# A change to a kernel

A Trainium2 kernel in Tile for eight cores. Each change is traced through the code before it is run; then its result is given, and at the end why.

## The inputs

From the reference program:

~~~python
kernel_name = 'mk_decoder_preln_d1_seqx_r8_4354c8'
~~~

The reference program's inputs, by name, type and shape, before any split over the cores:

~~~text
x: bfloat16 [4, 256, 256]
ctx_1024: bfloat16 [4, 256, 128]
L0_attn_w_atten: bfloat16 [768, 256]
L0_attn_w_proj: bfloat16 [256, 256]
L0_xattn_Wq: bfloat16 [128, 128]
L0_xattn_bq: bfloat16 [128]
L0_xattn_Wk: bfloat16 [128, 128]
L0_xattn_bk: bfloat16 [128]
L0_ffn_W_up: bfloat16 [1024, 256]
L0_ffn_W_gate: bfloat16 [1024, 256]
L0_ffn_W_down: bfloat16 [256, 1024]
~~~

## The kernel

This version passes the check below.

~~~python
import numpy as np
import ml_dtypes
import concourse.bass as bass
from concourse import mybir
BF = mybir.dt.bfloat16
F32 = mybir.dt.float32
I16 = mybir.dt.int16
A = mybir.AluOpType
ACT = mybir.ActivationFunctionType
X = mybir.AxisListType.X
ET = mybir.EngineType
NEG = -1.0e30
def input_shard_spec():
    b = ("core_a", "core_b")
    return {"x": (b, None, None), "ctx_1024": (b, None, None)}
def _consts():
    p = np.arange(128)
    theta = 10000.0 ** (-(2.0 * (p % 8)) / 16.0)
    ang = theta[:, None] * np.arange(256)[None, :]
    rope = np.concatenate([np.cos(ang), np.sin(ang)], axis=1)
    mb = np.where(np.arange(129)[None, :] > 2 * (p % 64)[:, None] + 1, NEG, 0.0)
    pm = ((p // 8) % 4)[:, None] == np.arange(4)[None, :]
    b = ml_dtypes.bfloat16
    return mb.astype(b), rope.astype(b), pm.astype(np.float32)
def kernel(tc, ins, outs):
    nc = tc.nc
    out = outs[0]
    mb_np, rope_np, pm_np = _consts()
    mb_d = nc.inline_tensor(mb_np, name="k_mask")
    rope_d = nc.inline_tensor(rope_np, name="k_rope")
    pm_d = nc.inline_tensor(pm_np, name="k_parity")
    with (
        tc.sbuf_pool(name="sb", bufs=1) as sb,
        tc.psum_pool(name="psW", bufs=1) as psW,
        tc.psum_pool(name="psA", bufs=3) as psA,
        tc.psum_pool(name="psS", bufs=4) as psS,
        tc.manual_schedule(engines={ET.PE, ET.Activation, ET.DVE, ET.Pool, ET.SP}),
    ):
        def bank(name, shape, dt=F32):
            return psA.tile(shape, dt, name=name, tag="m")
        def sbank(name, shape, dt=F32):
            return psS.tile(shape, dt, name=name, tag="s")
        T = lambda name, shape, dt=BF: sb.tile(shape, dt, name=name)
        mm = nc.tensor.matmul
        trn = nc.tensor.transpose
        ts, tt, stt = nc.vector.tensor_scalar, nc.vector.tensor_tensor, nc.vector.scalar_tensor_tensor
        act = nc.scalar.activation
        vcopy, scopy, pcopy = nc.vector.tensor_copy, nc.scalar.copy, nc.gpsimd.tensor_copy
        x_sb = T("x_sb", [128, 2, 256])
        ctx = T("ctx", [128, 2, 128])
        wq = T("wq", [128, 128])
        wk = T("wk", [128, 128])
        wT = T("wT", [128, 2, 768])
        wpT = T("wpT", [128, 2, 256])
        rope_t = T("rope_t", [128, 512])
        bq = T("bq", [128, 1])
        pm = T("pm", [128, 4], F32)
        mb = T("mb", [128, 129])
        wp = T("wp", [128, 2, 256])
        wu = T("wu", [128, 2, 1024])
        wg = T("wg", [128, 2, 1024])
        wd = T("wd", [128, 8, 256])
        nc.sync.dma_start(out=x_sb[:], in_=ins["x"][0].rearrange("(a p) d -> p a d", p=128))
        nc.scalar.preload_act_table_set("natural_log_exp_and_others")
        nc.scalar.dma_start(out=ctx[:], in_=ins["ctx_1024"][0].rearrange("(a p) d -> p a d", p=128))
        nc.scalar.dma_start(out=wq[:], in_=ins["L0_xattn_Wq"][:, :])
        nc.scalar.dma_start(out=wk[:], in_=ins["L0_xattn_Wk"][:, :])
        nc.sync.dma_start_transpose(out=wT[:], in_=ins["L0_attn_w_atten"][:, :])
        nc.sync.dma_start_transpose(out=wpT[:], in_=ins["L0_attn_w_proj"][:, :])
        nc.sync.dma_start_transpose(out=wu[:], in_=ins["L0_ffn_W_up"][:, :])
        nc.sync.dma_start_transpose(out=wg[:], in_=ins["L0_ffn_W_gate"][:, :])
        nc.sync.dma_start_transpose(out=wd[:], in_=ins["L0_ffn_W_down"][:, :])
        wsrc = T("wsrc", [128, 512])
        eps = T("eps", [128, 1], F32)
        nc.vector.memset(wsrc[:], 0.0)
        nc.vector.memset(eps[:], 1e-5)
        ident = T("ident", [128, 128])
        nc.gpsimd.memset(ident[:], 0.0)
        nc.gpsimd.affine_select(out=ident[:], in_=ident[:], compare_op=A.not_equal, fill=1.0, base=0, pattern=[[-1, 128]], channel_multiplier=1)
        nc.gpsimd.dma_start(out=bq[:], in_=ins["L0_xattn_bq"].rearrange("(p o) -> p o", o=1))
        nc.gpsimd.dma_start(out=pm[:], in_=pm_d[:, :])
        nc.gpsimd.dma_start(out=rope_t[:], in_=rope_d[:, :])
        nc.gpsimd.dma_start(out=mb[:], in_=mb_d[:, :])
        nc.gpsimd.dma_start(out=wp[:], in_=ins["L0_attn_w_proj"].rearrange("(a p) d -> p a d", p=128))
        h_po = nc.gpsimd.snap(nc.gpsimd.partition_id() % 2)
        cosk, sink = rope_t[:, 0:256], rope_t[:, 256:512]
        ones = T("ones", [128, 128], F32)
        onec = T("onec", [128, 1])
        vx = T("vx", [128, 2, 16, 17])
        XA = T("XA", [128, 2, 256])
        XI = T("XI", [128, 2, 256])
        RM = T("RM", [128, 2, 256])
        msk = T("msk", [128, 128])
        sel = T("sel", [128, 64])
        ropq = T("ropq", [128, 2, 128])
        pcopy(sel[:], ident[:, bass.ds(h_po, 64, 2)])
        for i in range(2):
            pcopy(ropq[:, i, :], rope_t[:, i * 256 : i * 256 + 256][:, bass.ds(h_po, 128, 2)])
        pcopy(msk[:], mb[:, bass.ds(1 - h_po, 128)])
        nc.gpsimd.memset(vx[:, :, :, 16:17], 1.0)
        nc.gpsimd.memset(onec[:], 1.0)
        nc.gpsimd.memset(ones[:], 1.0)
        nc.gpsimd.memset(XI[:], 0.0)
        for i in range(2):
            pcopy(XI[:, i, 128 * i : 128 * i + 128], ident[:])
        wb = psW.tile([128, 512], F32, name="wb")
        def warm(n, w=512):
            for _ in range(n):
                mm(wb[:, 0:w], lhsT=wsrc[:, 0:128], rhs=wsrc[:, 0:w], start=True, stop=True)
        warm(3)
        h_pe = nc.tensor.snap(nc.tensor.partition_id() % 2)
        warm(4)
        st1 = T("st1", [128, 2, 6], F32)
        mv1 = T("mv1", [128, 2, 2], F32)
        rs1 = [T(f"rs1{i}", [128, 1], F32) for i in range(2)]
        xn = [T(f"xn{i}", [128, 256]) for i in range(2)]
        ctxT = T("ctxT", [128, 256], F32)
        g32 = T("g32", [128, 129], F32)
        t32 = T("t32", [128, 256], F32)
        xT = T("xT", [128, 2, 2, 128])
        for i in range(2):
            nc.vector.bn_stats(st1[:, i, :], x_sb[:, i, :])
            nc.vector.bn_aggr(mv1[:, i, :], st1[:, i, :])
            act(rs1[i][:], mv1[:, i, 1:2], ACT.Ln, bias=eps[:, 0:1])
            act(rs1[i][:], rs1[i][:], ACT.Exp, scale=-0.5)
        for i in range(2):
            ts(xn[i][:], x_sb[:, i, :], mv1[:, i, 0:1], rs1[i][:], op0=A.subtract, op1=A.mult)
        p_x = [bank(f"p_x{t}", [128, 2, 128], BF) for t in range(2)]
        p_ct = bank("p_ct", [128, 256], BF)
        def xtrans(t):
            for d in range(2):
                trn(p_x[t][:, d, :], xn[t][:, d * 128 : d * 128 + 128], ident[:])
        xtrans(0)
        for i in range(2):
            trn(p_ct[:, i * 128 : i * 128 + 128], ctx[:, i, :], ident[:])
        scopy(xT[:, 0], p_x[0][:])
        xtrans(1)
        vcopy(xT[:, 1], p_x[1][:])
        scopy(ctxT[:], p_ct[:])
        qp = bank("p_q", [128, 2, 128])
        for e in range(2):
            for d in range(2):
                mm(qp[:, e, :].rearrange("p (t q) -> p t q", t=2), lhsT=wT[:, d, e:256:2], rhs=xT[:, :, d, bass.ds(h_pe, 64, 2)], start=(d == 0), stop=(d == 1))
        kp = bank("p_k", [128, 2, 256])
        for e in range(2):
            for d in range(2):
                mm(kp[:, e, :].rearrange("p (t q) -> p t q", t=2), lhsT=wT[:, d, 256 + e : 512 : 2], rhs=xT[:, :, d, :], start=(d == 0), stop=(d == 1))
        qs = T("qs", [128, 2, 128])
        ks = T("ks", [128, 2, 256])
        scopy(qs[:], qp[:])
        p_g = bank("p_g", [128, 129])
        mm(p_g[:, 0:128], lhsT=wq[:], rhs=wk[:], start=True, stop=False, skip_group_check=True)
        mm(p_g[:, 128:129], lhsT=wk[:], rhs=bq[:], start=False, stop=True, skip_group_check=True)
        vcopy(g32[:], p_g[:])
        for e in range(2):
            scopy(ks[:, e, :], kp[:, e, :])
        vp = bank("p_v", [128, 2, 256])
        for t in range(2):
            for d in range(2):
                mm(vp[:, t, :], lhsT=xT[:, t, d, :], rhs=wT[:, d, 512:768], start=(d == 0), stop=(d == 1))
        p_t = bank("p_t", [128, 256])
        mm(p_t[:], lhsT=g32[:, 0:128], rhs=ctxT[:], start=True, stop=True)
        act(t32[:], p_t[:], ACT.Identity, bias=g32[:, 128:129])
        scopy(vx[:, :, :, 0:16], vp[:].rearrange("p t (h d) -> p t h d", d=16))
        qT = T("qT", [128, 2, 128])
        kT = T("kT", [128, 2, 256])
        qm = [T(f"qm{pr}", [128, 2, 2, 128]) for pr in range(2)]
        def rope(dst, src, c, s, n, nm):
            a, b = T("ra" + nm, [128, 2, n]), T("rb" + nm, [128, 2, n])
            tt(a[:], src[:], c.unsqueeze(1).to_broadcast([128, 2, n]), op=A.mult)
            tt(b[:], src[:], s.unsqueeze(1).to_broadcast([128, 2, n]), op=A.mult)
            tt(dst[:, 0, :], a[:, 0, :], b[:, 1, :], op=A.subtract)
            tt(dst[:, 1, :], a[:, 1, :], b[:, 0, :], op=A.add)
        def qmask(pr, a, eng):
            eng.tensor_scalar(qm[pr][:, :, a, :], qT[:], pm[:, 2 * pr + a : 2 * pr + a + 1], None, op0=A.mult)
        rope(qT, qs, ropq[:, 0, :], ropq[:, 1, :], 128, "q")
        for a in range(2):
            qmask(0, a, nc.vector)
            qmask(1, a, nc.gpsimd)
        rope(kT, ks, cosk, sink, 256, "k")
        idr = ident[:, 0:64].unsqueeze(1).to_broadcast([128, 2, 64])
        a2 = lambda ap: ap.rearrange("p (a q) -> p a q", a=2)
        def s_mask(s):
            mm(a2(s[:, 0:256])[:, :, 0:64], lhsT=msk[:], rhs=idr, start=True, stop=False, skip_group_check=True)
            mm(a2(s[:, 256:384]), lhsT=msk[:], rhs=idr, start=False, stop=False, skip_group_check=True)
        def s_qk(pr, js, ss):
            for e in range(2):
                for j, s in zip(js, ss):
                    r = slice(32 * j, 32 * j + 32)
                    mm(a2(s[:, 0:256]), lhsT=kT[r, e, 0:128], rhs=qm[pr][r, e, :, :], start=False, stop=False, skip_group_check=True)
            for e in range(2):
                for j, s in zip(js, ss):
                    r = slice(32 * j, 32 * j + 32)
                    mm(a2(s[:, 256:384]), lhsT=kT[r, e, 128:256], rhs=qm[pr][r, e, :, 64:128], start=False, stop=(e == 1), skip_group_check=True)
        PT = [[T(f"PT{pr}{j}", [128, 384]) for j in range(4)] for pr in range(2)]
        def s_exp(pr, j, s):
            act(PT[pr][j][:], s[:], ACT.Exp, scale=0.25)
        S0 = [sbank("s", [128, 384]) for _ in range(4)]
        for s in S0:
            s_mask(s)
        en = bank("p_en", [128, 2, 256])
        for i in range(2):
            mm(en[:, i, :], lhsT=t32[:, i * 128 : i * 128 + 128], rhs=ctxT[:], start=True, stop=True)
        nmx = T("nmx", [128, 2], F32)
        ea = T("ea", [128, 2, 256])
        es = T("es", [128, 2], F32)
        er = T("er", [128, 2], F32)
        nc.vector.tensor_reduce(nmx[:], en[:], axis=X, op=A.max, negate=True)
        s_qk(0, range(4), S0)
        s_exp(0, 0, S0[0])
        s_exp(0, 1, S0[1])
        for i in range(2):
            act(ea[:, i, :], en[:, i, :], ACT.Exp, bias=nmx[:, i : i + 1], accum_out=es[:, i : i + 1])
        p_xo = bank("p_xo", [128, 2, 128])
        for n in range(2):
            for t in range(2):
                mm(p_xo[:, n, t * 64 : t * 64 + 64], lhsT=x_sb[:, t, n * 128 : n * 128 + 128], rhs=sel[:], start=(n == 0 and t == 0), stop=(n == 1 and t == 1), skip_group_check=True)
        xoT = T("xoT", [128, 2, 128])
        vcopy(xoT[:], p_xo[:])
        asum = [T(f"asum{m}", [128, 1], F32) for m in range(3)]
        scl = [T(f"scl{m}", [128, 1], F32) for m in range(3)]
        inv = [T(f"inv{m}", [128, 1], F32) for m in range(3)]
        sgd = T("sgd", [128, 1], F32)
        wf = [
            lambda g: wu[:, :, g * 512 : g * 512 + 512],
            lambda g: wg[:, :, g * 512 : g * 512 + 512],
            lambda g: wd[:, g * 4 : g * 4 + 4, :],
        ]
        gsh = [[128, 2, 512], [128, 2, 512], [128, 4, 256]]
        aw = [T(f"aw{m}", [128, 2048]) for m in range(3)]
        tern = [[T(f"tn{m}{g}", gsh[m]) for g in range(2)] for m in range(3)]
        terni = [[T(f"ti{m}{g}", gsh[m], I16) for g in range(2)] for m in range(3)]
        def wabs(m):
            src = (wu, wg, wd)[m][:].rearrange("p a b -> p (a b)")
            for g in range(2):
                sl = slice(1024 * g, 1024 * g + 1024)
                ts(aw[m][:, sl].bitcast(I16), src[:, sl].bitcast(I16), 0x7FFF, None, op0=A.bitwise_and)
        def absum(m):
            p = bank(f"p_ab{m}", [128, 1])
            for b in range(16):
                mm(p[:], lhsT=aw[m][:, b * 128 : b * 128 + 128], rhs=onec[:], start=(b == 0), stop=(b == 15))
            return p
        def wtot(m):
            q = bank(f"p_sc{m}", [128, 1])
            mm(q[:], lhsT=ones[:], rhs=asum[m][:], start=True, stop=True)
            return q
        def wscale(m, q):
            ts(scl[m][:], q[:], 1.0 / 262144.0, 1e-8, op0=A.mult, op1=A.add)
            nc.vector.reciprocal(inv[m][:], scl[m][:])
        def tern1(m, g):
            ts(terni[m][g][:], wf[m](g), inv[m][:], -1.0, op0=A.mult, op1=A.max)
        def tern2(m, g):
            ts(tern[m][g][:], terni[m][g][:], 1.0, None, op0=A.min)
        def s1(g):
            ss = [sbank("s", [128, 384]) for _ in range(2)]
            for s in ss:
                s_mask(s)
            s_qk(1, (2 * g, 2 * g + 1), ss)
            return ss
        yp = None
        def av(pr, j):
            for a in range(2):
                h = 4 * j + 2 * pr + a
                mm(yp[:, h, :], lhsT=PT[pr][j][:, a * 128 : a * 128 + 128], rhs=vx[:, 0, h, :], start=(pr == 0 and j == 0 and a == 0), stop=False, skip_group_check=True)
            for a in range(2):
                h = 4 * j + 2 * pr + a
                mm(yp[64:128, h, :], lhsT=PT[pr][j][:, 256 + a * 64 : 320 + a * 64], rhs=vx[:, 1, h, :], start=False, stop=(pr == 1 and j == 3 and a == 1), skip_group_check=True)
        wabs(0)
        warm(1)
        pa0 = absum(0)
        vcopy(asum[0][:], pa0[:])
        wabs(1)
        ss = s1(0)
        s_exp(0, 2, S0[2])
        s_exp(0, 3, S0[3])
        s_exp(1, 0, ss[0])
        s_exp(1, 1, ss[1])
        q0 = wtot(0)
        wscale(0, q0)
        nc.vector.reciprocal(er[:], es[:])
        dg = T("dg", [128, 2, 128])
        for i in range(2):
            ts(dg[:, i, :], ident[:], er[:, i : i + 1], None, op0=A.mult)
        pat = bank("p_at", [128, 2, 256])
        for n in range(2):
            for m in range(2):
                mm(pat[:, n, m * 128 : m * 128 + 128], lhsT=ea[:, m, n * 128 : n * 128 + 128], rhs=dg[:, m, :], start=(n == 0 and m == 0), stop=(n == 1 and m == 1), skip_group_check=True)
        tern1(0, 0)
        vcopy(XA[:], pat[:])
        warm(1)
        ss = s1(1)
        s_exp(1, 2, ss[0])
        s_exp(1, 3, ss[1])
        p_m = bank("p_m", [128, 2, 256])
        for c in range(2):
            for n in range(2):
                mm(p_m[:, c, :], lhsT=wp[:, n, c * 128 : c * 128 + 128], rhs=XA[:, n, :], start=(n == 0), stop=(n == 1))
        yp = sbank("p_y", [128, 16, 17])
        vcopy(RM[:], p_m[:])
        av(0, 0)
        av(0, 1)
        accX = sbank("accX", [128, 256])
        accA = sbank("accA", [128, 256])
        for n in range(2):
            mm(accX[:], lhsT=xoT[:, n, :], rhs=XI[:, n, :], start=(n == 0), stop=False, skip_group_check=True)
        av(1, 0)
        for n in range(2):
            mm(accA[:], lhsT=xoT[:, n, :], rhs=XA[:, n, :], start=(n == 0), stop=False, skip_group_check=True)
        av(1, 1)
        av(0, 2)
        av(0, 3)
        yn = T("yn", [128, 256])
        yT = T("yT", [128, 2, 128])
        rl = T("rl", [128, 16], F32)
        def ynorm(c):
            hs = slice(c * 8, c * 8 + 8)
            nc.vector.reciprocal(rl[:, hs], yp[:, hs, 16])
            tt(yn[:, c * 128 : c * 128 + 128].rearrange("p (h d) -> p h d", d=16), yp[:, hs, 0:16], rl[:, hs].unsqueeze(2).to_broadcast([128, 8, 16]), op=A.mult)
        def ytrans(c):
            p = bank("p_yT", [128, 128], BF)
            trn(p[:], yn[:, c * 128 : c * 128 + 128], ident[:])
            vcopy(yT[:, c, :], p[:])
        def yproj(c):
            mm(accX[:], lhsT=yT[:, c, :], rhs=wpT[:, c, :], start=False, stop=(c == 1), skip_group_check=True)
            mm(accA[:], lhsT=yT[:, c, :], rhs=RM[:, c, :], start=False, stop=(c == 1), skip_group_check=True)
        tern2(0, 0)
        ynorm(0)
        warm(1)
        av(1, 2)
        ytrans(0)
        av(1, 3)
        ynorm(1)
        yproj(0)
        ytrans(1)
        yproj(1)
        pa1 = absum(1)
        def bn(src, nm):
            st = T("st" + nm, [128, 6], F32)
            mv = T("mv" + nm, [128, 2], F32)
            nc.vector.bn_stats(st[:], src)
            nc.vector.bn_aggr(mv[:], st[:])
            return mv
        def rstd(mv, nm):
            rs = T("rs" + nm, [128, 1], F32)
            act(rs[:], mv[:, 1:2], ACT.Ln, bias=eps[:, 0:1])
            act(rs[:], rs[:], ACT.Exp, scale=-0.5)
            return rs
        xAs = T("xAs", [128, 256], F32)
        mv2 = bn(accX[:], "2")
        scopy(xAs[:], accA[:])
        rs2 = rstd(mv2, "2")
        vcopy(asum[1][:], pa1[:])
        warm(1)
        q1 = wtot(1)
        tern1(0, 1)
        wscale(1, q1)
        x2p = T("x2p", [128, 256], F32)
        stt(x2p[:], xAs[:], rs2[:, 0:1], accX[:], op0=A.mult, op1=A.add)
        mv3 = bn(x2p[:], "3")
        rs3 = rstd(mv3, "3")
        tern2(0, 1)
        warm(3)
        x3 = T("x3", [128, 256])
        ts(x3[:], x2p[:], mv3[:, 0:1], rs3[:, 0:1], op0=A.subtract, op1=A.mult)
        p3 = bank("p_x3", [128, 2, 128], BF)
        for d in range(2):
            trn(p3[:, d, :], x3[:, d * 128 : d * 128 + 128], ident[:])
        x3T = T("x3T", [128, 2, 128])
        tern1(1, 0)
        vcopy(x3T[:], p3[:])
        tern2(1, 0)
        tern1(1, 1)
        tern2(1, 1)
        wabs(2)
        m2 = T("m2", [128, 1], F32)
        x2 = T("x2", [128, 256], F32)
        nc.gpsimd.tensor_tensor(m2[:], mv2[:, 0:1], rs2[:], op=A.mult)
        nc.gpsimd.tensor_scalar(x2[:], x2p[:], m2[:, 0:1], None, op0=A.subtract)
        hT = [T(f"hT{g}", [128, 4, 128]) for g in range(2)]
        sl_ = [T(f"silu{g}", [128, 4, 128]) for g in range(2)]
        ug = [[sbank(n, [128, 4, 128]) for n in ("up", "gp")] for g in range(2)]
        for g, k in [(0, 0), (1, 0), (0, 1), (1, 1)]:
            for e in range(4):
                for d in range(2):
                    mm(ug[g][k][:, e, :], lhsT=tern[k][g][:, d, e * 128 : e * 128 + 128], rhs=x3T[:, d, :], start=(d == 0), stop=(d == 1))
        pa2 = absum(2)
        vcopy(asum[2][:], pa2[:])
        q2 = wtot(2)
        wscale(2, q2)
        tt(sgd[:], scl[1][:], scl[2][:], op=A.mult)
        for g in range(2):
            act(sl_[g][:], ug[g][0][:], ACT.Silu, scale=scl[0][:])
        po = bank("p_o", [128, 256])
        for g in range(2):
            tt(hT[g][:], ug[g][1][:], sl_[g][:], op=A.mult)
            tern1(2, g)
            tern2(2, g)
        for e in range(8):
            mm(po[:], lhsT=hT[e // 4][:, e % 4, :], rhs=tern[2][e // 4][:, e % 4, :], start=(e == 0), stop=(e == 7))
        mine = T("mine", [128, 256])
        stt(mine[:], po[:], sgd[:, 0:1], x2[:], op0=A.mult, op1=A.add)
        every = T("every", [128, 8, 256])
        with tc.collective(replica_groups=[list(range(8))], shared_outs=[every[:]], sems=1) as cc:
            (recv,) = cc.sems
            cc.remote_dma_broadcast_einops(every[:], mine[:], remote_sem=recv, repeat="R p f -> S p R f")
            cc.wait_inc(recv, 16, acquire=[every[:]])
        ev = every[:].rearrange("p (b h) d -> p b (h d)", h=2)
        ov = out[:, :, :].rearrange("b (p h) d -> p b (h d)", h=2)
        nc.sync.dma_start(out=ov[0:64], in_=ev[0:64])
        nc.scalar.dma_start(out=ov[64:128], in_=ev[64:128])
~~~

## The check

Each version is built for the chip and then run in the instruction-level simulator with its race detector on. The run must end, and the outputs must be finite and agree with the reference within bounds. A version can fail by a data race, a semaphore race, a deadlock, NaN or inf, wrong values, a read of memory that it has not written, or a refusal by the build. The simulator fills memory that was never written with NaN and refuses most reads of bytes that still belong to an earlier tile. Tile gives a tile its slot at its first write; tiles of one tag take their slots in the order in which the code first writes them, while other ready work may be reordered; a deadlock over slots is found when the kernel is built.

## Change 1, to the kernel above

~~~diff
--- before.py
+++ after.py
@@ -12,7 +12,14 @@
 NEG = -1.0e30
 def input_shard_spec():
     b = ("core_a", "core_b")
-    return {"x": (b, None, None), "ctx_1024": (b, None, None)}
+    c = b + ("hbm",)
+    return {
+        "x": (b, None, None),
+        "ctx_1024": (b, None, None),
+        "L0_ffn_W_up": (c, None),
+        "L0_ffn_W_gate": (c, None),
+        "L0_ffn_W_down": (None, c),
+    }
 def _consts():
     p = np.arange(128)
     theta = 10000.0 ** (-(2.0 * (p % 8)) / 16.0)
@@ -57,35 +64,37 @@
         pm = T("pm", [128, 4], F32)
         mb = T("mb", [128, 129])
         wp = T("wp", [128, 2, 256])
-        wu = T("wu", [128, 2, 1024])
-        wg = T("wg", [128, 2, 1024])
-        wd = T("wd", [128, 8, 256])
+        ws = T("ws", [128, 3, 256])
         nc.sync.dma_start(out=x_sb[:], in_=ins["x"][0].rearrange("(a p) d -> p a d", p=128))
         nc.scalar.preload_act_table_set("natural_log_exp_and_others")
         nc.scalar.dma_start(out=ctx[:], in_=ins["ctx_1024"][0].rearrange("(a p) d -> p a d", p=128))
+        nc.scalar.dma_start(out=rope_t[:], in_=rope_d[:, :])
         nc.scalar.dma_start(out=wq[:], in_=ins["L0_xattn_Wq"][:, :])
-        nc.scalar.dma_start(out=wk[:], in_=ins["L0_xattn_Wk"][:, :])
         nc.sync.dma_start_transpose(out=wT[:], in_=ins["L0_attn_w_atten"][:, :])
         nc.sync.dma_start_transpose(out=wpT[:], in_=ins["L0_attn_w_proj"][:, :])
-        nc.sync.dma_start_transpose(out=wu[:], in_=ins["L0_ffn_W_up"][:, :])
-        nc.sync.dma_start_transpose(out=wg[:], in_=ins["L0_ffn_W_gate"][:, :])
-        nc.sync.dma_start_transpose(out=wd[:], in_=ins["L0_ffn_W_down"][:, :])
         wsrc = T("wsrc", [128, 512])
         eps = T("eps", [128, 1], F32)
         nc.vector.memset(wsrc[:], 0.0)
         nc.vector.memset(eps[:], 1e-5)
+        onec = T("onec", [128, 1])
+        ones = T("ones", [128, 128], F32)
+        part = T("part", [128, 4], F32)
+        nc.vector.memset(part[:], 0.0)
+        nc.vector.memset(onec[:], 1.0)
+        nc.vector.memset(ones[:], 1.0)
         ident = T("ident", [128, 128])
         nc.gpsimd.memset(ident[:], 0.0)
         nc.gpsimd.affine_select(out=ident[:], in_=ident[:], compare_op=A.not_equal, fill=1.0, base=0, pattern=[[-1, 128]], channel_multiplier=1)
+        nc.gpsimd.dma_start(out=ws[:, 0, :], in_=ins["L0_ffn_W_up"][:, :])
+        nc.gpsimd.dma_start(out=ws[:, 1, :], in_=ins["L0_ffn_W_gate"][:, :])
+        nc.gpsimd.dma_start(out=ws[:, 2, :].rearrange("p (a e) -> p a e", a=2), in_=ins["L0_ffn_W_down"].rearrange("(a p) e -> p a e", p=128))
+        nc.gpsimd.dma_start(out=wk[:], in_=ins["L0_xattn_Wk"][:, :])
         nc.gpsimd.dma_start(out=bq[:], in_=ins["L0_xattn_bq"].rearrange("(p o) -> p o", o=1))
         nc.gpsimd.dma_start(out=pm[:], in_=pm_d[:, :])
-        nc.gpsimd.dma_start(out=rope_t[:], in_=rope_d[:, :])
         nc.gpsimd.dma_start(out=mb[:], in_=mb_d[:, :])
         nc.gpsimd.dma_start(out=wp[:], in_=ins["L0_attn_w_proj"].rearrange("(a p) d -> p a d", p=128))
         h_po = nc.gpsimd.snap(nc.gpsimd.partition_id() % 2)
         cosk, sink = rope_t[:, 0:256], rope_t[:, 256:512]
-        ones = T("ones", [128, 128], F32)
-        onec = T("onec", [128, 1])
         vx = T("vx", [128, 2, 16, 17])
         XA = T("XA", [128, 2, 256])
         XI = T("XI", [128, 2, 256])
@@ -98,15 +107,13 @@
             pcopy(ropq[:, i, :], rope_t[:, i * 256 : i * 256 + 256][:, bass.ds(h_po, 128, 2)])
         pcopy(msk[:], mb[:, bass.ds(1 - h_po, 128)])
         nc.gpsimd.memset(vx[:, :, :, 16:17], 1.0)
-        nc.gpsimd.memset(onec[:], 1.0)
-        nc.gpsimd.memset(ones[:], 1.0)
         nc.gpsimd.memset(XI[:], 0.0)
         for i in range(2):
             pcopy(XI[:, i, 128 * i : 128 * i + 128], ident[:])
-        wb = psW.tile([128, 512], F32, name="wb")
+        wb = [psW.tile([128, 512], F32, name="wb", tag="w")]
         def warm(n, w=512):
             for _ in range(n):
-                mm(wb[:, 0:w], lhsT=wsrc[:, 0:128], rhs=wsrc[:, 0:w], start=True, stop=True)
+                mm(wb[0][:, 0:w], lhsT=wsrc[:, 0:128], rhs=wsrc[:, 0:w], start=True, stop=True)
         warm(3)
         h_pe = nc.tensor.snap(nc.tensor.partition_id() % 2)
         warm(4)
@@ -131,12 +138,18 @@
             for d in range(2):
                 trn(p_x[t][:, d, :], xn[t][:, d * 128 : d * 128 + 128], ident[:])
         xtrans(0)
-        for i in range(2):
-            trn(p_ct[:, i * 128 : i * 128 + 128], ctx[:, i, :], ident[:])
         scopy(xT[:, 0], p_x[0][:])
         xtrans(1)
+        for i in range(2):
+            trn(p_ct[:, i * 128 : i * 128 + 128], ctx[:, i, :], ident[:])
         vcopy(xT[:, 1], p_x[1][:])
         scopy(ctxT[:], p_ct[:])
+        aw = T("aw", [128, 768])
+        ts(aw[:].bitcast(I16), ws[:].rearrange("p a b -> p (a b)").bitcast(I16), 0x7FFF, None, op0=A.bitwise_and)
+        p_g = bank("p_g", [128, 129])
+        mm(p_g[:, 0:128], lhsT=wq[:], rhs=wk[:], start=True, stop=False, skip_group_check=True)
+        mm(p_g[:, 128:129], lhsT=wk[:], rhs=bq[:], start=False, stop=True, skip_group_check=True)
+        vcopy(g32[:], p_g[:])
         qp = bank("p_q", [128, 2, 128])
         for e in range(2):
             for d in range(2):
@@ -148,12 +161,14 @@
         qs = T("qs", [128, 2, 128])
         ks = T("ks", [128, 2, 256])
         scopy(qs[:], qp[:])
-        p_g = bank("p_g", [128, 129])
-        mm(p_g[:, 0:128], lhsT=wq[:], rhs=wk[:], start=True, stop=False, skip_group_check=True)
-        mm(p_g[:, 128:129], lhsT=wk[:], rhs=bq[:], start=False, stop=True, skip_group_check=True)
-        vcopy(g32[:], p_g[:])
         for e in range(2):
             scopy(ks[:, e, :], kp[:, e, :])
+        p_ab = bank("p_ab", [128, 4])
+        for m in range(3):
+            for b in range(2):
+                mm(p_ab[:, m : m + 1], lhsT=aw[:, m * 256 + b * 128 : m * 256 + b * 128 + 128], rhs=onec[:], start=(m == 0 and b == 0), stop=(m == 2 and b == 1), skip_group_check=True)
+        asum = T("asum", [128, 3], F32)
+        vcopy(asum[:], p_ab[:, 0:3])
         vp = bank("p_v", [128, 2, 256])
         for t in range(2):
             for d in range(2):
@@ -161,6 +176,10 @@
         p_t = bank("p_t", [128, 256])
         mm(p_t[:], lhsT=g32[:, 0:128], rhs=ctxT[:], start=True, stop=True)
         act(t32[:], p_t[:], ACT.Identity, bias=g32[:, 128:129])
+        p_tot = bank("p_tot", [128, 4])
+        mm(p_tot[:, 0:3], lhsT=ones[:], rhs=asum[:], start=True, stop=True)
+        scopy(part[:, 0:3], p_tot[:, 0:3])
+        sums = T("sums", [128, 8, 4], F32)
         scopy(vx[:, :, :, 0:16], vp[:].rearrange("p t (h d) -> p t h d", d=16))
         qT = T("qT", [128, 2, 128])
         kT = T("kT", [128, 2, 256])
@@ -177,6 +196,10 @@
         for a in range(2):
             qmask(0, a, nc.vector)
             qmask(1, a, nc.gpsimd)
+        with tc.collective(replica_groups=[list(range(8))], shared_outs=[sums[:]], sems=1) as cc:
+            (recv,) = cc.sems
+            cc.remote_dma_broadcast_einops(sums[:], part[:], remote_sem=recv, repeat="R p f -> S p R f")
+            cc.wait_inc(recv, 16, acquire=[sums[:]])
         rope(kT, ks, cosk, sink, 256, "k")
         idr = ident[:, 0:64].unsqueeze(1).to_broadcast([128, 2, 64])
         a2 = lambda ap: ap.rearrange("p (a q) -> p a q", a=2)
@@ -217,40 +240,17 @@
                 mm(p_xo[:, n, t * 64 : t * 64 + 64], lhsT=x_sb[:, t, n * 128 : n * 128 + 128], rhs=sel[:], start=(n == 0 and t == 0), stop=(n == 1 and t == 1), skip_group_check=True)
         xoT = T("xoT", [128, 2, 128])
         vcopy(xoT[:], p_xo[:])
-        asum = [T(f"asum{m}", [128, 1], F32) for m in range(3)]
-        scl = [T(f"scl{m}", [128, 1], F32) for m in range(3)]
-        inv = [T(f"inv{m}", [128, 1], F32) for m in range(3)]
+        p_w = bank("p_w", [128, 3, 2, 128], BF)
+        for m in range(3):
+            for c in range(2):
+                trn(p_w[:, m, c, :], ws[:, m, c * 128 : c * 128 + 128], ident[:])
+        tot = T("tot", [128, 3], F32)
+        scl = T("scl", [128, 3], F32)
+        inv = T("inv", [128, 3], F32)
         sgd = T("sgd", [128, 1], F32)
-        wf = [
-            lambda g: wu[:, :, g * 512 : g * 512 + 512],
-            lambda g: wg[:, :, g * 512 : g * 512 + 512],
-            lambda g: wd[:, g * 4 : g * 4 + 4, :],
-        ]
-        gsh = [[128, 2, 512], [128, 2, 512], [128, 4, 256]]
-        aw = [T(f"aw{m}", [128, 2048]) for m in range(3)]
-        tern = [[T(f"tn{m}{g}", gsh[m]) for g in range(2)] for m in range(3)]
-        terni = [[T(f"ti{m}{g}", gsh[m], I16) for g in range(2)] for m in range(3)]
-        def wabs(m):
-            src = (wu, wg, wd)[m][:].rearrange("p a b -> p (a b)")
-            for g in range(2):
-                sl = slice(1024 * g, 1024 * g + 1024)
-                ts(aw[m][:, sl].bitcast(I16), src[:, sl].bitcast(I16), 0x7FFF, None, op0=A.bitwise_and)
-        def absum(m):
-            p = bank(f"p_ab{m}", [128, 1])
-            for b in range(16):
-                mm(p[:], lhsT=aw[m][:, b * 128 : b * 128 + 128], rhs=onec[:], start=(b == 0), stop=(b == 15))
-            return p
-        def wtot(m):
-            q = bank(f"p_sc{m}", [128, 1])
-            mm(q[:], lhsT=ones[:], rhs=asum[m][:], start=True, stop=True)
-            return q
-        def wscale(m, q):
-            ts(scl[m][:], q[:], 1.0 / 262144.0, 1e-8, op0=A.mult, op1=A.add)
-            nc.vector.reciprocal(inv[m][:], scl[m][:])
-        def tern1(m, g):
-            ts(terni[m][g][:], wf[m](g), inv[m][:], -1.0, op0=A.mult, op1=A.max)
-        def tern2(m, g):
-            ts(tern[m][g][:], terni[m][g][:], 1.0, None, op0=A.min)
+        ti = T("ti", [128, 3, 256], I16)
+        tw = T("tw", [128, 3, 256])
+        tern = T("tern", [128, 8, 3, 2, 128])
         def s1(g):
             ss = [sbank("s", [128, 384]) for _ in range(2)]
             for s in ss:
@@ -265,50 +265,52 @@
             for a in range(2):
                 h = 4 * j + 2 * pr + a
                 mm(yp[64:128, h, :], lhsT=PT[pr][j][:, 256 + a * 64 : 320 + a * 64], rhs=vx[:, 1, h, :], start=False, stop=(pr == 1 and j == 3 and a == 1), skip_group_check=True)
-        wabs(0)
-        warm(1)
-        pa0 = absum(0)
-        vcopy(asum[0][:], pa0[:])
-        wabs(1)
         ss = s1(0)
         s_exp(0, 2, S0[2])
         s_exp(0, 3, S0[3])
         s_exp(1, 0, ss[0])
         s_exp(1, 1, ss[1])
-        q0 = wtot(0)
-        wscale(0, q0)
+        nc.vector.tensor_reduce(tot[:], sums[:, :, 0:3].rearrange("p r m -> p m r"), axis=X, op=A.add)
+        ts(scl[:], tot[:], 1.0 / 262144.0, 1e-8, op0=A.mult, op1=A.add)
+        nc.vector.reciprocal(inv[:], scl[:])
+        for m in range(3):
+            ts(ti[:, m, :], p_w[:, m].rearrange("p c e -> p (c e)"), inv[:, m : m + 1], -1.0, op0=A.mult, op1=A.max)
+        ts(tw[:], ti[:], 1.0, None, op0=A.min)
+        with tc.collective(replica_groups=[list(range(8))], shared_outs=[tern[:]], sems=1) as cc:
+            (recv,) = cc.sems
+            cc.remote_dma_broadcast_einops(tern[:].rearrange("p r m c e -> p r (m c e)"), tw[:].rearrange("p m f -> p (m f)"), remote_sem=recv, repeat="R p f -> S p R f")
+            cc.wait_inc(recv, 16, acquire=[tern[:]])
         nc.vector.reciprocal(er[:], es[:])
         dg = T("dg", [128, 2, 128])
         for i in range(2):
             ts(dg[:, i, :], ident[:], er[:, i : i + 1], None, op0=A.mult)
+        yp = psW.tile([128, 16, 17], F32, name="p_y", tag="w")
+        av(0, 0)
+        av(0, 1)
+        ss = s1(1)
+        s_exp(1, 2, ss[0])
+        s_exp(1, 3, ss[1])
         pat = bank("p_at", [128, 2, 256])
         for n in range(2):
             for m in range(2):
                 mm(pat[:, n, m * 128 : m * 128 + 128], lhsT=ea[:, m, n * 128 : n * 128 + 128], rhs=dg[:, m, :], start=(n == 0 and m == 0), stop=(n == 1 and m == 1), skip_group_check=True)
-        tern1(0, 0)
         vcopy(XA[:], pat[:])
-        warm(1)
-        ss = s1(1)
-        s_exp(1, 2, ss[0])
-        s_exp(1, 3, ss[1])
+        av(1, 0)
         p_m = bank("p_m", [128, 2, 256])
         for c in range(2):
             for n in range(2):
                 mm(p_m[:, c, :], lhsT=wp[:, n, c * 128 : c * 128 + 128], rhs=XA[:, n, :], start=(n == 0), stop=(n == 1))
-        yp = sbank("p_y", [128, 16, 17])
         vcopy(RM[:], p_m[:])
-        av(0, 0)
-        av(0, 1)
+        wb[0] = bank("wb2", [128, 512])
+        av(1, 1)
+        av(0, 2)
+        av(0, 3)
         accX = sbank("accX", [128, 256])
         accA = sbank("accA", [128, 256])
         for n in range(2):
             mm(accX[:], lhsT=xoT[:, n, :], rhs=XI[:, n, :], start=(n == 0), stop=False, skip_group_check=True)
-        av(1, 0)
         for n in range(2):
             mm(accA[:], lhsT=xoT[:, n, :], rhs=XA[:, n, :], start=(n == 0), stop=False, skip_group_check=True)
-        av(1, 1)
-        av(0, 2)
-        av(0, 3)
         yn = T("yn", [128, 256])
         yT = T("yT", [128, 2, 128])
         rl = T("rl", [128, 16], F32)
@@ -323,9 +325,7 @@
         def yproj(c):
             mm(accX[:], lhsT=yT[:, c, :], rhs=wpT[:, c, :], start=False, stop=(c == 1), skip_group_check=True)
             mm(accA[:], lhsT=yT[:, c, :], rhs=RM[:, c, :], start=False, stop=(c == 1), skip_group_check=True)
-        tern2(0, 0)
         ynorm(0)
-        warm(1)
         av(1, 2)
         ytrans(0)
         av(1, 3)
@@ -333,7 +333,7 @@
         yproj(0)
         ytrans(1)
         yproj(1)
-        pa1 = absum(1)
+        warm(4)
         def bn(src, nm):
             st = T("st" + nm, [128, 6], F32)
             mv = T("mv" + nm, [128, 2], F32)
@@ -349,16 +349,11 @@
         mv2 = bn(accX[:], "2")
         scopy(xAs[:], accA[:])
         rs2 = rstd(mv2, "2")
-        vcopy(asum[1][:], pa1[:])
-        warm(1)
-        q1 = wtot(1)
-        tern1(0, 1)
-        wscale(1, q1)
+        tt(sgd[:], scl[:, 1:2], scl[:, 2:3], op=A.mult)
         x2p = T("x2p", [128, 256], F32)
         stt(x2p[:], xAs[:], rs2[:, 0:1], accX[:], op0=A.mult, op1=A.add)
         mv3 = bn(x2p[:], "3")
         rs3 = rstd(mv3, "3")
-        tern2(0, 1)
         warm(3)
         x3 = T("x3", [128, 256])
         ts(x3[:], x2p[:], mv3[:, 0:1], rs3[:, 0:1], op0=A.subtract, op1=A.mult)
@@ -366,12 +361,7 @@
         for d in range(2):
             trn(p3[:, d, :], x3[:, d * 128 : d * 128 + 128], ident[:])
         x3T = T("x3T", [128, 2, 128])
-        tern1(1, 0)
         vcopy(x3T[:], p3[:])
-        tern2(1, 0)
-        tern1(1, 1)
-        tern2(1, 1)
-        wabs(2)
         m2 = T("m2", [128, 1], F32)
         x2 = T("x2", [128, 256], F32)
         nc.gpsimd.tensor_tensor(m2[:], mv2[:, 0:1], rs2[:], op=A.mult)
@@ -382,21 +372,14 @@
         for g, k in [(0, 0), (1, 0), (0, 1), (1, 1)]:
             for e in range(4):
                 for d in range(2):
-                    mm(ug[g][k][:, e, :], lhsT=tern[k][g][:, d, e * 128 : e * 128 + 128], rhs=x3T[:, d, :], start=(d == 0), stop=(d == 1))
-        pa2 = absum(2)
-        vcopy(asum[2][:], pa2[:])
-        q2 = wtot(2)
-        wscale(2, q2)
-        tt(sgd[:], scl[1][:], scl[2][:], op=A.mult)
+                    mm(ug[g][k][:, e, :], lhsT=tern[:, 4 * g + e, k, d, :], rhs=x3T[:, d, :], start=(d == 0), stop=(d == 1))
         for g in range(2):
-            act(sl_[g][:], ug[g][0][:], ACT.Silu, scale=scl[0][:])
+            act(sl_[g][:], ug[g][0][:], ACT.Silu, scale=scl[:, 0:1])
         po = bank("p_o", [128, 256])
         for g in range(2):
             tt(hT[g][:], ug[g][1][:], sl_[g][:], op=A.mult)
-            tern1(2, g)
-            tern2(2, g)
         for e in range(8):
-            mm(po[:], lhsT=hT[e // 4][:, e % 4, :], rhs=tern[2][e // 4][:, e % 4, :], start=(e == 0), stop=(e == 7))
+            mm(po[:], lhsT=hT[e // 4][:, e % 4, :], rhs=tern[:, e, 2].rearrange("p c d -> p (c d)"), start=(e == 0), stop=(e == 7))
         mine = T("mine", [128, 256])
         stt(mine[:], po[:], sgd[:, 0:1], x2[:], op0=A.mult, op1=A.add)
         every = T("every", [128, 8, 256])
~~~

### Trace

1. Hunks in order.
- Shard spec: W_up, W_gate and W_down are split eight ways.
- Loads: `ws` [128,3,256] replaces wu, wg and wd. rope_t moves to the Activation queue, wk to Pool. Three FFN transposes go. onec, ones and `part` are set on VectorE.
- `wb` becomes a one-element list with tag "w".
- p_ct transposes follow xtrans(1); one `aw` [128,768]; p_g moves before qp.
- `p_ab` [128,4], `asum` [128,3], `p_tot`, `part`; then a collective into `sums` [128,8,4].
- Six weight transposes go into `p_w`; the old absum and ternary helpers go.
- tot, scl, inv, ti and tw, then a collective into `tern` [128,8,3,2,128].
- `yp` moves to tag "w"; av and s1 calls are reordered; `wb[0]` becomes "wb2" in tag "m".
- Warm calls are removed or moved; the FFN matmuls read `tern`.

2. Do the shard shapes fit? The old transposes into [128,2,1024] and [128,8,256] fix W_up as [1024,256] and W_down as [256,1024]. Eight shards give [128,256] and [256,128]. The first matches `ws[:, 0, :]`; the second, as "(a p) e -> p a e", gives [128,2,128], which is the view written. How mesh axis "hbm" is defined is not printed. The order of cores does not matter for values: slot r of `tern` carries the same hidden block in up, gate and down, and the sum over e covers all eight slots. Only distinct shards are needed.

3. Is the ternary layout right? For m=0, c=1, the transpose gives p_w[d,0,1,f] = W_up[128r+f, 128+d]. Consumer `tern[:, 4 * g + e, k, d, :]` has d on partitions and f as columns, contracting with `x3T[:, d, :]`. First trip g=0,e=0 uses slot 0; middle g=1,e=0 uses slot 4; last g=1,e=3 uses slot 7. These are the old columns g*512+e*128. For m=2, p_w[f,2,c,d] = W_down[128c+d, 128r+f]; `tern[:, e, 2]` flattened is [f,256], paired with hT block e. The layout agrees.

4. Does the scale come out right? In `p_ab`, (m=0,b=0) starts and clears the bank's bits. Column 0 accumulates at b=1. Column 1 at b=0 has a clear bit and overwrites, then adds at b=1; column 2 likewise. The Trainium skill's PSUM page states this overwrite where the bit is clear. Only columns 0:3 are read. The ones matmul gives the shard total on every partition. `part` column 3 is zero from the memset, so the broadcast sends no unwritten bytes. The reduce over "p m r" sums eight ranks to [128,3]; 1/262144 matches 1024*256. Correct.

5. Operand rules: p_w is 3*2*128*2 = 1536 bytes, one bank. Bf16 transposes write even, unit-step runs. VectorE reads p_w from PSUM with an fp32 [128,1] scalar and writes int16 to SBUF; only one input is PSUM. `ones` and `asum` are both fp32. Scale `scl[:, 0:1]` is [128,1]. Legal.

6. Could the three slots of tag "m" lock? First writes run: p_x0, p_x1, p_ct, p_g, qp, kp, p_ab, vp, p_t, p_tot, en, p_xo, p_w, pat, p_m, two p_yT, wb2, p_x3, po. p_g needs p_x0 free: `scopy(xT[:, 0], ...)` needs only xtrans(0). qp needs `vcopy(xT[:, 1], ...)`; kp needs `scopy(ctxT...)`, both after finished PE work. p_ab needs p_g's copy to g32; vp needs qs; p_t needs ks; p_tot needs asum, which VectorE issues after g32. en needs t32's read of p_t or a later release, all queued earlier on ScalarE. p_w is held until ti, which waits for sums; VectorE issues ti before dg, and pat follows dg. p_m follows. At wb2 the earlier tiles have readers already queued, and with wb2 live two slots remain for p_x3 and po. No cycle.

7. Tag "w", one slot: does any warm call touch the old wb after yp's first write? Calls to warm are 3 and 4 early, then 4 after yproj(1) and 3 after rstd. The old single calls between are all removed, and `wb[0] = bank("wb2", ...)` precedes the late ones. So yp waits only for early matmuls, on the same in-order PE queue.

8. Tag "s", four slots: S0 takes all. s1(0) needs S0[0] and S0[1], released by s_exp(0,0) and (0,1), queued before. s1(1) needs S0[2] and S0[3], released by the next two exps. accX and accA take the tiles of exps (1,0) and (1,1). The ug tiles take the second s1 pair and then accX and accA, whose readers (bn, scopy, stt) precede x3T. These waits all drain.

9. yp accumulation: `start` is true only at pr=0,j=0,a=0, still its first matmul. Each head's full-width write precedes its 64:128 add. The last call is av(1,3), where stop is set. PT[0][0], PT[0][1], then PT[1][0], have exps queued before their av. Reordering does not change sums.

10. Do the new collectives block? Pool issues qmask before the first collective; its input `part` needs only local matmuls. The second needs tw, which needs sums from all cores' first sends. Later Pool work includes m2 and x2. No core's first send depends on a second. Each has its own sems block and the same form, "R p f -> S p R f" with 16, as the final exchange. How the builder assigns those semaphores is not printed. `part` and `tw` are not rewritten after sending; `acquire` covers sums and tern before their readers.

11. Could the wpT transpose overlap a remote write? The debugging page's condition needs a cycle in which each sending core also transposes. Tile serializes transposes against remote sends, so a core with wpT pending has not sent, and the cycle does not close.

12. Moved reads: rope_t is loaded on Activation and read by `pcopy(ropq...)` under Tile's dependency; onec and ones are set by VectorE before p_ab and p_tot. aw reads ws after three DMAs by tile dependency. SBUF use shrinks, since aw, tern and terni lose most of their size.

13. Weighing: no fault was found in shapes, slots or values. The riskiest access is peers' remote writes into `tern` while the FFN matmuls wait; `cc.wait_inc(recv, 16, acquire=[tern[:]])` closes it. The remaining doubt is the unseen semaphore allocation and mesh axis. The forecast is a pass.

Verdict before the run: it passes the check (chance of passing: 82 in 100).

### Result

The version passed the check.

## Why change 1 passed

A near version read memory that it had not written, or went out of bounds:

~~~text
concourse.bass_interp.WorkerFailure: Worker process crashed during simulation: 5 (exit code 1), 7 (exit code 1), 8 (exit code 1)
Worker 5 raised RuntimeError: Attempt to read data for sbuf tensor part_247 (id: 44) accessed memory that's partially uninitialized
(The other workers' errors are in this exception's `raised`, and on stderr.)
~~~

From that version to this one:

~~~diff
--- before.py
+++ after.py
@@ -79,4 +79,6 @@
         onec = T("onec", [128, 1])
         ones = T("ones", [128, 128], F32)
+        part = T("part", [128, 4], F32)
+        nc.vector.memset(part[:], 0.0)
         nc.vector.memset(onec[:], 1.0)
         nc.vector.memset(ones[:], 1.0)
@@ -109,8 +111,8 @@
         for i in range(2):
             pcopy(XI[:, i, 128 * i : 128 * i + 128], ident[:])
-        wb = psW.tile([128, 512], F32, name="wb")
+        wb = [psW.tile([128, 512], F32, name="wb", tag="w")]
         def warm(n, w=512):
             for _ in range(n):
-                mm(wb[:, 0:w], lhsT=wsrc[:, 0:128], rhs=wsrc[:, 0:w], start=True, stop=True)
+                mm(wb[0][:, 0:w], lhsT=wsrc[:, 0:128], rhs=wsrc[:, 0:w], start=True, stop=True)
         warm(3)
         h_pe = nc.tensor.snap(nc.tensor.partition_id() % 2)
@@ -177,5 +179,4 @@
         p_tot = bank("p_tot", [128, 4])
         mm(p_tot[:, 0:3], lhsT=ones[:], rhs=asum[:], start=True, stop=True)
-        part = T("part", [128, 4], F32)
         scopy(part[:, 0:3], p_tot[:, 0:3])
         sums = T("sums", [128, 8, 4], F32)
@@ -284,5 +285,5 @@
         for i in range(2):
             ts(dg[:, i, :], ident[:], er[:, i : i + 1], None, op0=A.mult)
-        yp = sbank("p_y", [128, 16, 17])
+        yp = psW.tile([128, 16, 17], F32, name="p_y", tag="w")
         av(0, 0)
         av(0, 1)
@@ -295,5 +296,4 @@
                 mm(pat[:, n, m * 128 : m * 128 + 128], lhsT=ea[:, m, n * 128 : n * 128 + 128], rhs=dg[:, m, :], start=(n == 0 and m == 0), stop=(n == 1 and m == 1), skip_group_check=True)
         vcopy(XA[:], pat[:])
-        warm(1)
         av(1, 0)
         p_m = bank("p_m", [128, 2, 256])
@@ -302,4 +302,5 @@
                 mm(p_m[:, c, :], lhsT=wp[:, n, c * 128 : c * 128 + 128], rhs=XA[:, n, :], start=(n == 0), stop=(n == 1))
         vcopy(RM[:], p_m[:])
+        wb[0] = bank("wb2", [128, 512])
         av(1, 1)
         av(0, 2)
~~~

The riskiest place is the first broadcast. It sends `part[:]`, all four columns of a [128,4] tile, while the only computed write is `scopy(part[:, 0:3], p_tot[:, 0:3])`. Column 3 is padding, which the reduce over `sums[:, :, 0:3]` skips, but the send still reads it. `nc.vector.memset(part[:], 0.0)` fills it, and the three sums later overwrite columns 0 to 2.

The near version creates `part` beside `p_tot` with no memset. Column 3 therefore has no writer, and its simulator run stopped with `Attempt to read data for sbuf tensor part_247 (id: 44) accessed memory that's partially uninitialized`. "Partially" fits three written columns of four. The message names no instruction, but `cc.remote_dma_broadcast_einops(sums[:], part[:], ...)` is the only read of that tile in the kernel, so it is the reader.

The deciding rule is the checker's: a send such as this one, which reads never-written bytes of an SBUF tile, is refused. It comes from the message and the stated check. Moving the declaration up serves only to place the memset early; the memset is what matters. Whether the unread column would hurt a chip was not run.

The trace in hindsight. Step 4 decided it: "`part` column 3 is zero from the memset, so the broadcast sends no unwritten bytes."

Step 12 is false in "aw, tern and terni lose most of their size": `tern` stays at 8·3·2·128·2 = 12288 bytes per partition, the same as the old six tiles. Use still shrinks: wu, wg, wd, aw, tern and terni took 49152; ws, aw, ti, tw and tern take 18432.

Step 11 is false in "each sending core also transposes": the debugging page's SEngine cycle needs this at only one SEngine.

Steps 2 and 10 left the mesh axis and semaphore allocation open; the pass settles both for the simulator. Step 11's hang on a chip was not run.

To carry over. When a tile is padded and a collective sends the whole of it, check that every sent column is written first, even those that no receiver uses.
